# Hybrid layers: attention, selective scan, feed-forward, grouped-query attention and routed adapters

A Trainium2 kernel in raw Bass, and a series of changes to it. Each change is traced through the code, then its result is given.

The kernel runs a list of items (attention, feed-forward, selective scan, grouped-query attention, adapters, top-k feed-forward) over two batches, and each engine walks the same list in its own instruction stream. SP streams weight units through a ring and GpSimd splits them into high and low parts for three-term matmuls on the PE. In the scan, ACT makes the decay `m_dA`, GpSimd makes the input `m_u`, DVE scans pairs of states into four `m_h` slots and multiplies them by C into `m_hc`, and the PE sums the products in PSUM bank 7. Ordering between engines is by hand-placed semaphores: `did` issues and waits for completion, `go` only issues, `need` waits for another engine's next increment, `reuse` guards a buffer, and `claim` guards a PSUM bank.

## The inputs

The reference program's inputs, by name, type and shape:

~~~text
L0_attn_a_x: float32 [2, 512, 512]
L0_attn_a_w_q: float32 [512, 512]
L0_attn_a_w_k: float32 [512, 512]
L0_attn_a_w_v: float32 [512, 512]
L0_attn_a_w_o: float32 [512, 512]
L0_attn_b_W_in: float32 [2048, 512]
L0_attn_b_conv_w: float32 [1024, 4]
L0_attn_b_conv_b: float32 [1024]
L0_attn_b_W_x: float32 [64, 1024]
L0_attn_b_W_dt: float32 [1024, 32]
L0_attn_b_b_dt: float32 [1024]
L0_attn_b_A_log: float32 [1024, 16]
L0_attn_b_D: float32 [1024]
L0_attn_b_W_out: float32 [512, 1024]
L0_ffn_w_gate: float32 [1376, 512]
L0_ffn_b_gate: float32 [1376]
L0_ffn_w_up: float32 [1376, 512]
L0_ffn_b_up: float32 [1376]
L0_ffn_w_down: float32 [512, 1376]
L0_ffn_b_down: float32 [512]
L1_attn_a_wq: float32 [4096, 512]
L1_attn_a_wk: float32 [1024, 512]
L1_attn_a_wv: float32 [1024, 512]
L1_attn_a_wo: float32 [512, 4096]
L1_attn_b_w_gate: float32 [1376, 512]
L1_attn_b_w_up: float32 [1376, 512]
L1_attn_b_w_down: float32 [512, 1376]
L1_ffn_route_w: float32 [8, 512]
L1_ffn_A: float32 [8, 16, 512]
L1_ffn_Bw: float32 [8, 512, 16]
~~~

## The kernel

This version passes the check below. Parts that the changes do not touch are left out, as marked.

~~~python
from contextlib import ExitStack
import numpy as np
import concourse.bass as bass
from concourse import mybir
F32 = mybir.dt.float32
F32R = mybir.dt.float32r
I32 = mybir.dt.int32
BF16 = mybir.dt.bfloat16
ALU = mybir.AluOpType
ACT = mybir.ActivationFunctionType
AX = mybir.AxisListType
P = 128
B, L, H = 2, 512, 512
TT, HC = L // P, H // P
INTER = 1376
FK = -(-INTER // P)
D_IN, N_ST, R_DT, K_CONV = 1024, 16, 32, 4
DT = D_IN // P
A_HEADS, A_DK = 32, 16
G_KV, G_REP, G_HD = 8, 4, 128
GH = G_KV * G_REP
SYS, IMG = 35, 107
E, R_LORA = 8, 16
EW = E * R_LORA + E
A_TURN, A_VALUES = 3, 5
ARENA = 19300
TOPK = INTER // 2
TK_W = [512, 512, INTER - 1024]
LN_EPS, RMS_EPS = 1e-5, 1e-6
RING, RING_IN = 8, 4
HL = L // 2
QS = 8
# ... lines 33 to 42 left out
UNIT_AT = {n: i for i, n in enumerate(unit_names())}
def schedule():
    s = []
    def ffn(b):
        return [("ffn", b, k) for k in range(FK + 1)]
    def scan(b):
        return [("scan", b, half, i, q) for half in range(2) for i in range(DT) for q in range(N_ST // QS)]
    def back(b):
        return [("mback", b, i) for i in range(DT + 1)]
    def mix(a, c):
# ... lines 53 to 97 left out
def columns(widths):
    at, out = 0, {}
    for name, w in widths:
        out[name] = (at, at + w)
        at += w
    return out, at
CONST, CONST_W = columns([("ident", P), ("mask", P), ("key_scale", P), ("cos", L), ("sin", L), ("rev", E)])
SMALL, SMALL_W = columns([("b_gate", FK), ("b_up", FK), ("conv_w", DT * K_CONV), ("conv_b", DT), ("b_dt", DT), ("D", DT),
                          ("A_log", DT * N_ST), ("W_x", DT * 64), ("W_dt", D_IN), ("route_A", HC * (E * R_LORA + E)), ("Bw", H)])
SEMS = """const_in small_in bdown_in x_in x_out unit_in_0 unit_in_1 unit_in_2 unit_in_3
# ... lines 108 to 129 left out
def hybrid_layers(nc, x_d, units_d, const_d, small_d, bdown_d, out_d):
# ... lines 131 to 138 left out
    with ExitStack() as ctx:
        def sb(name, shape, dt=F32):
            return ctx.enter_context(nc.sbuf_tensor(name, shape, dt))
        s = {n: ctx.enter_context(nc.semaphore(n)) for n in SEMS}
# ... lines 143 to 169 left out
        cuts = {}
        def cut(stage, words, parts=1, dt=F32):
            at = cuts.get(stage, 0)
            cuts[stage] = at + words
            base, size = areas["rows" if stage in ("n", "l") else "stages"]
            assert cuts[stage] <= size, (stage, cuts[stage])
            t = nc.alloc_sbuf_tensor_at(f"{stage}_{at}", [P, words * 4 // mybir.dt.size(dt)], dt, offset=base + 4 * at, align_bytes=4)
            return t[:, :] if parts == 1 else t[:, :].rearrange("p (a c) -> p a c", a=parts)
        xn = cut("n", TT * H, TT)
# ... lines 179 to 185 left out
        a_sum, a_inv = cut("a", 16), cut("a", 8)
        m_xs = cut("m", DT * L, DT)
        cuts["m_front"] = cuts["m"]
        m_bc = cut("m", 2 * N_ST * HL, 2 * N_ST)
        m_e, m_l, m_v = cut("m", HL), cut("m", HL), cut("m", HL)
        m_dt, m_dtx = cut("m", 2 * HL, 2), cut("m", 2 * HL, 2)
        m_dA, m_u, m_hc = cut("m", 4 * HL, 4), cut("m", 4 * HL, 4), cut("m", 4 * HL, 4)
        m_h = cut("m", 4 * HL, 4)
        m_last = cut("m", DT * N_ST)
        m_pad = cut("m_front", 2 * 516, 2)
        m_acc = cut("m_front", 1024, 2)
# ... lines 197 to 223 left out
        l_whT = cut("l", L)
        l_eq, l_rank, l_hot = cut("l", TT * E, TT), cut("l", TT * E, TT), cut("l", TT * E, TT)
        l_max, l_first = cut("l", TT), cut("l", TT)
        ps = ctx.enter_context(nc.psum_tensor("ps", [P, 8, 512], F32))
        def col(name, lo=0, hi=None):
            a, b = (CONST if name in CONST else SMALL)[name]
            t = const if name in CONST else small
            return t[:, a + lo:(a + hi if hi is not None else b)]
        def across(ap, n):
            return ap.unsqueeze(ap.ndim).broadcast_to(list(ap.shape) + [n])
        ident = col("ident")
        stack_d = nc.dram_tensor("stack_scratch", (B, 2, 4, A_HEADS, A_DK, L), F32, kind="Internal").ap()
        bc_d = nc.dram_tensor("bc_scratch", (B, 2 * N_ST, L), F32, kind="Internal").ap()
        def counting(eng, step=None):
            made, seen, uses = {}, {}, {}
            def did(ins, sem=None):
                sem = step if sem is None else sem
                ins.then_inc(sem, 1)
                made[sem.name] = made.get(sem.name, 0) + 1
                eng.wait_ge(sem, made[sem.name])
            def go(ins, sem=None):
                sem = step if sem is None else sem
                ins.then_inc(sem, 1)
                made[sem.name] = made.get(sem.name, 0) + 1
            def need(sem, k=1):
                seen[sem.name] = seen.get(sem.name, 0) + k
                eng.wait_ge(sem, seen[sem.name])
            def reuse(name, sem, depth=1, step=1):
                uses[name] = uses.get(name, 0) + 1
                if uses[name] > depth:
                    eng.wait_ge(sem, step * (uses[name] - depth))
            def f_reuse():
                uses["f"] = uses.get("f", 0) + 1
                if uses["f"] > 2:
                    eng.wait_ge(s["unit_used"], down_units[uses["f"] - 3] + 1)
            def skip_f():
                uses["f"] = uses.get("f", 0) + 1
            return dict(did=did, go=go, need=need, reuse=reuse, f_reuse=f_reuse, skip_f=skip_f)
        block = ctx.enter_context(nc.Block())
        @block.sync
        def _(sp):
            c = counting(sp)
            sp.dma_start(const[:, :], const_d).then_inc(s["const_in"], 16)
            for b in range(B):
                sp.dma_start(x[:, b], x_d[b].rearrange("(t p) h -> p t h", p=P)).then_inc(s["x_in"], 16)
            sp.dma_start(small[:, :], small_d).then_inc(s["small_in"], 16)
            sp.dma_start(bdown[:, :], bdown_d.partition_broadcast(P)).then_inc(s["bdown_in"], 16)
            at = {"u": 0, "bc": 0}
            def load_units(upto):
                while at["u"] < min(upto, len(order)):
                    u = at["u"]
                    if u >= RING_IN:
                        sp.wait_ge(s["unit_split"], u - RING_IN + 1)
                    sp.dma_start(w_in[:, u % RING_IN], units_d[UNIT_AT[order[u]]]).then_inc(unit_in[u % RING_IN], 16)
                    at["u"] += 1
            def load_bc(b, half):
                for r in range(0, 2 * N_ST, 4):
                    sp.dma_start(m_bc[:, r:r + 4], bc_d[b, r:r + 4, half * HL:(half + 1) * HL].partition_broadcast(P))\
                        .then_inc(s["m_bc_in"], 16)
            for n, it in enumerate(items):
                nxt = first_unit[n] + len(item_units(it))
                b = it[1]
                if it[0] == "attn_qkv":
                    load_units(first_unit[n] + 2 * HC)
                    for qk in range(2):
                        for m in range(HC):
                            for part, sem, src in ((0, s["a_hi"], a_hi), (1, s["a_lo"], a_lo)):
                                c["need"](sem)
                                for r in range(2):
                                    slot = 2 * part + r if qk == 0 else 2 * r + part
                                    sp.dma_start(stack_d[b, qk, slot, 8 * m:8 * m + 8].rearrange("h r t -> (h r) t"), src[:, m % 2].bitcast(F32))\
                                        .then_inc(stack_out[m % 2], 16)
                    load_units(nxt)
                elif it[0] == "attn_heads":
                    for r in range(2):
                        sp.wait_ge(stack_out[r], 4 * 16 * HC * (b + 1))
                    for j in range(A_HEADS // 2):
                        c["reuse"]("stack", s["a_values"], 2, 2 * TT)
                        for qk, dst in ((0, a_q), (1, a_k)):
                            for h in range(2):
                                sp.dma_start(dst[64 * h:64 * h + 64, j % 2].bitcast(F32), stack_d[b, qk, :, 2 * j + h])\
                                    .then_inc(stack_in[j % 2], 16)
                elif it[0] == "mfront":
                    load_units(nxt)
                    c["need"](s["m_rows_kept"])
                    sp.dma_start(bc_d[b], m_ssmT[R_DT:R_DT + 2 * N_ST, :]).then_inc(s["m_bc_out"], 16)
                    sp.wait_ge(s["m_bc_out"], 16 * (b + 1))
                    load_bc(b, 0)
                elif it[0] == "scan" and it[2:] == (1, 0, 0):
                    load_units(first_unit[n] + RING_IN)
                    sp.wait_ge(s["m_hc"], (2 * b + 1) * DT * N_ST // 2)
                    load_bc(b, 1)
                    load_units(nxt)
                else:
                    load_units(nxt)
            for b in range(B):
                sp.wait_ge(s["x_added"], row_done[b])
                sp.dma_start(out_d[b].rearrange("(t p) h -> p t h", p=P), x[:, b]).then_inc(s["x_out"], 16)
            sp.wait_ge(s["x_out"], 16 * B)
        @block.gpsimd
        def _(pool):
            c = counting(pool)
            need = c["need"]
            at, ropes = {"u": 0}, {"all": 0, "q": 0}
            pool.wait_ge(s["const_in"], 16)
            def split_units(upto):
                while at["u"] < min(upto, len(order)):
                    u = at["u"]
                    raw, r = w_in[:, u % RING_IN], u % RING
                    pool.wait_ge(unit_in[u % RING_IN], 16 * (u // RING_IN + 1))
                    if u >= RING:
                        pool.wait_ge(s["unit_used"], u - RING + 1)
                    c["did"](nc.gpsimd.tensor_scalar(w_hi[:, r], raw, 1.0, 1.0, ALU.mult, ALU.mult), s["unit_hi"])
                    c["did"](nc.gpsimd.tensor_tensor(w_lo[:, r], raw, w_hi[:, r].bitcast(F32), ALU.subtract), s["unit_split"])
                    at["u"] += 1
            for n, it in enumerate(items):
                if it[0] == "scan":
                    _, b, half, i, q = it
                    split_units(min(first_unit[n] + RING - 1, first_unit[n] + 4))
                    if q == 0:
                        c["need"](s["m_dtx"])
                        if i == 0:
                            pool.wait_ge(s["m_bc_in"], 16 * (2 * N_ST // 4) * (2 * b + half + 1))
                    for st in range(q * QS, (q + 1) * QS, 2):
                        c["reuse"]("m_u", s["m_h"], 2, 2)
                        slot = st // 2 % 2 * 2
                        c["did"](nc.gpsimd.tensor_tensor(m_u[:, slot:slot + 2], m_dtx[:, i % 2].unsqueeze(1).broadcast_to([P, 2, HL]),
                                                      m_bc[:, st:st + 2], ALU.mult), s["m_u"])
                elif it[0] == "gqa":
                    names = item_units(it)
                    for k, name in enumerate(names):
                        if name[0] not in ("gk", "gq"):
                            continue
                        split_units(first_unit[n] + min(k + RING - 1, len(names)))
                        need(s["g_swap"], 2)
                        sw = g_sw[:, ropes["all"] % 2]
                        c["did"](nc.gpsimd.tensor_tensor(sw, sw, col("sin"), ALU.mult), s["g_rot"])
                        ropes["all"] += 1
                        if name[0] == "gq":
                            need(s["g_q_high"])
                            r = ropes["q"] % 2
                            c["did"](nc.gpsimd.tensor_tensor(g_q_lo[:, r], g_qk[:, r], g_q_hi[:, r].bitcast(F32), ALU.subtract), s["g_q_split"])
                            ropes["q"] += 1
                    split_units(first_unit[n] + len(names))
                else:
                    split_units(first_unit[n] + len(item_units(it)))
        @block.tensor
        def _(pe):
            c = counting(pe)
            need = c["need"]
            T = nc.tensor
            drains, drained = {}, {}
            at = {"u": 0, "owed": 0, "stacks": [0, 0]}
            def claim(bank, sem):
                if bank in drained:
                    pe.wait_ge(*drained[bank])
                drains[sem.name] = drains.get(sem.name, 0) + 1
                drained[bank] = (sem, drains[sem.name])
                return ps[:, bank]
            def mm(out, lhsT, rhs, start, stop, sem=None):
                ins = T.matmul(out, lhsT, rhs, start=start, stop=stop)
                if sem is not None:
                    ins.then_inc(sem, 1)
                elif at["owed"]:
                    ins.then_inc(s["unit_used"], at["owed"])
                    at["owed"] = 0
            def mm3(out, lhi, llo, rhi, rlo, start, stop, sem=None):
                mm(out, llo, rhi, start, False)
                mm(out, lhi, rlo, False, False)
                mm(out, lhi, rhi, False, stop, sem)
            def turn(out, in_, sem=None):
                ins = T.transpose(out, in_, ident)
                if sem is not None:
                    ins.then_inc(sem, 1)
            def unit(name, ahead=0):
                u = at["u"] + ahead
                assert order[u] == name, (order[u], name)
                pe.wait_ge(s["unit_split"], u + 1)
                return w_hi[:, u % RING], w_lo[:, u % RING]
            def release(k=1):
                at["u"] += k
                at["owed"] += k
            def project(bank_ap, name, b, sem):
                hi, lo = unit(name)
                for k in range(HC):
                    w = slice(k * P, (k + 1) * P)
                    mm3(bank_ap, hi[:, w], lo[:, w], hT_hi[:, b, k], hT_lo[:, b, k], k == 0, k == HC - 1,
                        sem if k == HC - 1 else None)
                release()
            def rows(bank_ap, names, src_hi, src_lo, t, width, sem):
                for k in range(HC):
                    hi, lo = unit(names[k], k)
                    w = slice(t * P, (t + 1) * P)
                    mm3(bank_ap[:, 0:width], src_hi[:, k, w], src_lo[:, k, w], hi[:, 0:width], lo[:, 0:width],
                        k == 0, k == HC - 1, sem if k == HC - 1 else None)
            def turn_tiles(src, turned, drain):
                for k in range(HC):
                    o = claim(k, drain)
                    for t in range(TT):
                        turn(o[:, t * P:(t + 1) * P], src[:, t, k * P:(k + 1) * P], turned if t == TT - 1 else None)
            def ln(b):
                need(s["ln_rows"], TT)
                turn_tiles(xn, s["ln_turned"], s["ln_lo"])
                need(s["ln_lo"], HC)
# ... lines 428 to 435 left out
            def attn_heads(b):
                steps = A_HEADS * TT
                for n in range(steps + A_VALUES):
                    if n < steps:
                        j, h, t = n // 8, n // 4 % 2, n % 4
                        if n % 8 == 0:
                            at["stacks"][j % 2] += 64
                            pe.wait_ge(stack_in[j % 2], at["stacks"][j % 2])
                        k = slice(64 * h, 64 * h + 64)
                        mm(claim(n % 4, s["a_exp"]), a_q[k, j % 2, t * P:(t + 1) * P], a_k[k, j % 2, :], True, True, s["a_scores"])
# ... lines 446 to 478 left out
            def ffn(b, k):
                if k < FK:
                    project(claim(4, s["f_gated"]), ("fg", k), b, s["f_gate"])
                    project(claim(5, s["f_mul"]), ("fu", k), b, s["f_up"])
                if k:
                    down(("fd", k - 1), k - 1, FK - 1, s["f_split"], s["f_acc"])
            def mfront(b):
                for i in range(DT):
                    project(claim(4 + i % 2, s["m_pad"]), ("mx", i), b, s["m_proj"])
                need(s["m_silu"], DT)
                claim(6, s["m_ssm_kept"])
                for t in range(TT):
                    for i in range(DT):
                        mm(ps[:, 6, t * 64:(t + 1) * 64], m_xs[:, i, t * P:(t + 1) * P], col("W_x", i * 64, (i + 1) * 64),
                           i == 0, i == DT - 1, s["m_ssm"] if (t, i) == (TT - 1, DT - 1) else None)
                need(s["m_rows"])
                o = claim(7, s["m_rows_kept"])
                for t in range(TT):
                    turn(o[0:64, t * P:(t + 1) * P], m_ssm[:, t], s["m_turned"] if t == TT - 1 else None)
                need(s["m_rows_kept"])
            def scan(b, half, i, q):
                def time_step(i):
                    mm(claim(6, s["m_dt_clip"])[:, 0:HL], col("W_dt", i * P, (i + 1) * P)[0:R_DT],
                       m_ssmT[0:R_DT, half * HL:(half + 1) * HL], True, True, s["m_dt_pre"])
                if (i, q) == (0, 0):
                    time_step(0)
                if q == 0:
                    claim(7, s["m_y_kept"])
                for st in range(q * QS, (q + 1) * QS, 2):
                    need(s["m_hc"])
                    slot = st // 2 % 2 * 2
                    mm(ps[:, 7], ident, m_hc[:, slot:slot + 2].rearrange("p a t -> p (a t)"), st == 0, st == N_ST - 2, s["m_y"])
                if q == 0 and i + 1 < DT:
                    time_step(i + 1)
            def mback(b, i):
                if i < DT:
                    project(claim(4 + i % 2, s["f_gated"]), ("mg", i), b, s["f_gate"])
                    drains[s["f_mul"].name] += 1
                if i:
                    down(("mo", i - 1), i - 1, DT - 1, s["f_split"], s["f_acc"])
            def gqa(b):
                for half in range(2):
                    for t in range(TT):
                        rows(claim(t, s["g_v_kept"]), [("gv", half * HC + k) for k in range(HC)], hT_hi[:, b], hT_lo[:, b], t, 512, s["g_v"])
                    release(HC)
                project(claim(3, s["g_cos"]), ("gk", 0), b, s["g_k"])
                project(claim(7, s["g_cos"]), ("gq", 0), b, s["g_q"])
                project(claim(7, s["g_cos"]), ("gq", 1), b, s["g_q"])
                need(s["g_v_kept"], 2 * TT)
                def scores(h):
                    g = h // G_REP % 2
                    need(s["g_q_split"])
                    if h % G_REP == 0:
                        need(s["g_k_split"])
                    drains["g_exp"] = drains.get("g_exp", 0) + 1
                    for t in range(TT):
                        bank, at_s = g_bank[t]
                        if t:
# ... lines 537 to 547 left out
                def turns(h, t):
                    need(s["g_p"])
                    o = claim(4 + t % 2, s["g_pT_act"] if t else s["g_pT_dve"])
                    for kt in range(t + 1):
                        turn(o[:, kt * P:(kt + 1) * P], g_p[t][:, kt * P:(kt + 1) * P], s["g_turned"] if kt == t else None)
# ... lines 553 to 559 left out
                def out_rows(g, tiles):
                    if 0 in tiles:
                        need(s["g_lo"], G_REP)
                    for t in tiles:
                        o = claim(g_out_bank[t], s["x_added"])
                        for r in range(G_REP):
                            hi, lo = unit(("go", g * G_REP + r), r)
                            w = slice(t * P, (t + 1) * P)
                            mm3(o, g_a_hi[:, r, w], g_a_lo[:, r, w], hi, lo, r == 0, r == G_REP - 1,
# ... lines 569 to 572 left out
                for h in range(GH):
                    if h % G_REP == 1 and h > 1:
                        out_rows(h // G_REP - 1, [TT - 1])
                    if (h + 2) % G_REP == 0 and h + 2 < GH:
                        project(claim(3, s["g_cos"]), ("gk", (h + 2) // G_REP), b, s["g_k"])
                    if h + 2 < GH:
# ... lines 579 to 583 left out
                    if h + 1 < GH:
                        scores(h + 1)
                    if h % G_REP == 0 and h:
                        out_rows(h // G_REP - 1, range(TT - 1))
                values(GH - 1)
                out_rows(G_KV - 1, range(TT))
            def lora(b):
                for t in range(TT):
                    o = claim(4 + t // 2, s["l_read"]) if t % 2 == 0 else ps[:, 4 + t // 2]
                    a, w = t % 2 * EW, slice(t * P, (t + 1) * P)
                    for k in range(HC):
                        mm3(o[:, a:a + EW], hT_hi[:, b, k, w], hT_lo[:, b, k, w], ra_hi[:, k * EW:(k + 1) * EW],
                            ra_lo[:, k * EW:(k + 1) * EW], k == 0, k == HC - 1, s["l_h"] if k == HC - 1 and t % 2 else None)
                need(s["l_wh"])
                o = claim(6, s["l_kept"])
# ... lines 599 to 626 left out
        def _(act):
            c = counting(act, s["act_step"])
            did, go, need, reuse = c["did"], c["go"], c["need"], c["reuse"]
            A = nc.scalar.activation
            heads_done = {"a": 0, "g": 0, "swap": 0, "counts": 0}
            def ln(b):
                need(s["ln_stat"])
                did(A(sd[:, :], mv[:, :, 1], ACT.Sqrt, bias=eps[:, 0:1]), s["ln_sqrt"])
                for k in range(HC):
                    need(s["ln_turned"])
                    did(A(hT_hi[:, b, k], ps[:, k], ACT.Copy), s["ln_hi"])
# ... lines 638 to 662 left out
            def attn_out(b):
                for k in range(HC):
                    need(s["o_turned"])
                    did(A(a_oT_hi[:, k], ps[:, k], ACT.Copy), s["o_hi"])
            def ffn(b, k):
                if k < FK:
                    need(s["f_gate"])
                    reuse("f_g", s["f_mul"])
                    did(A(f_g[:, :], ps[:, 4], ACT.Silu, bias=col("b_gate", k, k + 1)), s["f_gated"])
            def mfront(b):
# ... lines 673 to 684 left out
                did(A(m_ssmT[0:64, :], ps[0:64, 7], ACT.Copy), s["m_rows_kept"])
            def scan(b, half, i, q):
                def time_step(i):
                    need(s["m_dt_pre"])
                    reuse("m_e", s["m_dt_sub"])
                    bias = col("b_dt", i, i + 1)
                    did(A(m_e, ps[:, 6, 0:HL], ACT.Abs, bias=bias))
                    did(A(m_e, m_e, ACT.Exp, scale=-1.0), s["m_dt_exp"])
                    did(A(m_l, m_e, ACT.Ln, bias=1.0), s["m_dt_ln"])
                if (i, q) == (0, 0):
                    time_step(0)
                if q == 0:
                    need(s["m_dtx"])
                for st in range(q * QS, (q + 1) * QS):
                    reuse("m_dA", s["m_h"], 4)
                    did(A(m_dA[:, st % 4], m_dt[:, i % 2], ACT.Exp, scale=negA[:, i * N_ST + st:i * N_ST + st + 1]), s["m_dA"])
                if q == 0 and i + 1 < DT:
                    time_step(i + 1)
            def mback(b, i):
                if i < DT:
                    need(s["f_gate"])
                    reuse("f_g", s["f_mul"])
                    did(A(f_g[:, :], ps[:, 4 + i % 2], ACT.Silu), s["f_gated"])
            def gqa(b):
                for half in range(2):
                    for t in range(TT):
                        need(s["g_v"])
                        did(A(g_v[:, t, half * 512:(half + 1) * 512], ps[:, t], ACT.Copy), s["g_v_kept"])
                def swap(bank, sem):
                    need(sem)
                    reuse("g_sw", s["g_roped"], 2)
                    sw = g_sw[:, heads_done["swap"] % 2]
                    heads_done["swap"] += 1
                    did(A(sw[0:64, :], ps[64:128, bank], ACT.Copy), s["g_swap"])
                    did(A(sw[64:128, :], ps[0:64, bank], ACT.Copy), s["g_swap"])
# ... lines 720 to 727 left out
                def keep_turned(t):
                    act.wait_ge(s["g_turned"], heads_done["g"] * TT + t + 1)
                    if heads_done["g"]:
                        act.wait_ge(s["g_values"], heads_done["g"])
                    did(A(g_pT[:, 0:t + 1, t * P:(t + 1) * P], ps[:, 4 + t % 2, 0:(t + 1) * P].rearrange("p (a c) -> p a c", c=P),
                          ACT.Copy), s["g_pT_act"])
                def keep_values(h):
                    need(s["g_values"])
                    if h % G_REP == 0:
                        reuse("g_a_hi", s["g_out"], 1, TT)
                    did(A(g_a_hi[:, h % G_REP], ps[:, 6], ACT.Copy), s["g_hi"])
                swap(3, s["g_k"])
                swap(7, s["g_q"])
                swap(7, s["g_q"])
                for h in range(GH):
                    for t in range(TT):
                        exp(t)
                    if (h + 2) % G_REP == 0 and h + 2 < GH:
                        swap(3, s["g_k"])
                    if h + 2 < GH:
# ... lines 748 to 754 left out
            def lora(b):
                need(s["l_turned"])
                did(A(l_whT, ps[:, 6], ACT.Copy), s["l_kept"])
            def topk(b):
# ... lines 759 to 771 left out
                        act.wait_ge(s["k_count"], bit * 2 + (first + r + 1))
                heads_done["counts"] += 62
                for k in range(FK):
                    kp = min(P, INTER - k * P)
                    need(s["k_turned"])
                    c["f_reuse"]()
                    did(A(f_hi[0:kp, k % 2], ps[0:kp, 4 + k % 2], ACT.Copy), s["k_hi"])
            stages = dict(ln=ln, attn_qkv=attn_qkv, attn_heads=attn_heads, attn_out=attn_out, ffn=ffn, mfront=mfront,
                          scan=scan, mback=mback, gqa=gqa, lora=lora, topk=topk)
            act.wait_ge(s["small_in"], 16)
            act.wait_ge(s["eps_set"], 2)
            did(A(negA[:, :], col("A_log"), ACT.Exp), s["negA_exp"])
            act.wait_ge(s["consts_ready"], 1)
            for it in items:
                if it[0] in ("ffn", "mback"):
                    if it[2] < (FK if it[0] == "ffn" else DT):
                        c["skip_f"]()
                stages[it[0]](*it[1:])
        @block.vector
        def _(dve):
            c = counting(dve, s["dve_step"])
            did, go, need, reuse = c["did"], c["go"], c["need"], c["reuse"]
            V = nc.vector
            done = {"a": 0, "g": 0, "bits": 0, "swap": 0}
            def split(hi, lo, src, sem):
                did(V.tensor_copy(hi, src))
                did(V.tensor_tensor(lo, src, hi.bitcast(F32), ALU.subtract), sem)
            def add_rows(b, t, bank):
                did(V.tensor_tensor(x[:, b, t], x[:, b, t], ps[:, bank], ALU.add), s["x_added"])
            def ln(b):
                for t in range(TT):
                    did(V.bn_stats(stat[:, t], x[:, b, t]))
                    did(V.bn_aggr(mv[:, t], stat[:, t]), s["ln_stat"] if t == TT - 1 else None)
                need(s["ln_sqrt"])
                did(V.reciprocal(sd[:, :], sd[:, :]))
                for t in range(TT):
                    did(V.tensor_scalar(xn[:, t], x[:, b, t], mv[:, t, 0:1], sd[:, t:t + 1], ALU.subtract, ALU.mult), s["ln_rows"])
                for k in range(HC):
                    need(s["ln_hi"])
                    did(V.tensor_tensor(hT_lo[:, b, k], ps[:, k], hT_hi[:, b, k].bitcast(F32), ALU.subtract), s["ln_lo"])
            def attn_qkv(b):
                for m in range(2 * HC):
                    need(s["a_hi"])
                    reuse(f"a_lo{m % 2}", stack_out[m % 2], 1, 4 * 16)
                    did(V.tensor_tensor(a_lo[:, m % 2], ps[:, 4 + m % 2], a_hi[:, m % 2].bitcast(F32), ALU.subtract), s["a_lo"])
            def attn_heads(b):
                base = done["a"]
                steps = A_HEADS * TT
                for n in range(steps + A_VALUES + 1):
# ... lines 821 to 827 left out
                    m = n - A_TURN - 1
                    if 0 <= m < steps and m % 2 == 0:
                        dve.wait_ge(s["a_turned"], base + m + 1)
                        if base + m >= 3:
                            dve.wait_ge(s["a_values"], base + m - 2)
                        did(V.tensor_copy(a_pT[:, m % 3], ps[:, 4 + m % 2]), s["a_pT_dve"])
                    m = n - A_VALUES - 1
                    if m >= 0 and m % 8 == 7:
                        j = m // 8
                        dve.wait_ge(s["a_values"], base + m + 1)
# ... lines 838 to 843 left out
            def attn_out(b):
                for k in range(HC):
                    need(s["o_hi"])
                    did(V.tensor_tensor(a_oT_lo[:, k], ps[:, k], a_oT_hi[:, k].bitcast(F32), ALU.subtract), s["o_lo"])
                for t in range(TT):
                    need(s["a_out"])
                    add_rows(b, t, 4 + t % 2)
            def add_accumulators(b, acc):
                for t in range(TT):
                    need(acc)
                    add_rows(b, t, t)
            def ffn(b, k):
                if k == 0:
                    for t in range(TT):
                        did(V.tensor_tensor(x[:, b, t], x[:, b, t], bdown[:, :], ALU.add))
                if k < FK:
                    need(s["f_gated"])
                    need(s["f_up"])
                    did(V.scalar_tensor_tensor(f_s[:, :], ps[:, 5], col("b_up", k, k + 1), f_g[:, :], ALU.add, ALU.mult), s["f_mul"])
                    c["f_reuse"]()
                    split(f_hi[:, k % 2], f_lo[:, k % 2], f_s[:, :], s["f_split"])
                else:
                    add_accumulators(b, s["f_acc"])
            def mfront(b):
                did(V.memset(m_pad[:, :, 0:K_CONV - 1], 0.0), s["m_pad_zero"])
                for i in range(DT):
                    need(s["m_pad"])
                    if i >= 2:
                        dve.wait_ge(s["m_silu"], b * DT + i - 1)
                    acc = m_acc[:, i % 2]
                    w = [col("conv_w", i * K_CONV + j, i * K_CONV + j + 1) for j in range(K_CONV)]
                    did(V.tensor_scalar(acc, m_pad[:, i % 2, 0:L], w[0], col("conv_b", i, i + 1), ALU.mult, ALU.add))
                    for j in range(1, K_CONV):
                        did(V.scalar_tensor_tensor(acc, m_pad[:, i % 2, j:j + L], w[j], acc, ALU.mult, ALU.add),
                            s["m_conv"] if j == K_CONV - 1 else None)
                need(s["m_ssm"])
                did(V.tensor_copy(m_ssm, ps[:, 6, 0:TT * 64].rearrange("p (t f) -> p t f", t=TT)), s["m_ssm_kept"])
                did(V.tensor_tensor(m_sq, m_ssm, m_ssm, ALU.mult))
                parts = ((0, R_DT), (R_DT, R_DT + N_ST), (R_DT + N_ST, R_DT + 2 * N_ST))
                for k, (lo, hi) in enumerate(parts):
                    ms = m_rms[:, k * TT:(k + 1) * TT]
                    did(V.reduce_sum(ms, m_sq[:, :, lo:hi], AX.X))
                    did(V.tensor_scalar(ms, ms, 1.0 / (hi - lo), None, ALU.mult), s["m_rms_in"] if k == 2 else None)
                need(s["m_rms_sqrt"])
                did(V.reciprocal(m_rms, m_rms))
                for k, (lo, hi) in enumerate(parts):
                    did(V.tensor_tensor(m_ssm[:, :, lo:hi], m_ssm[:, :, lo:hi], across(m_rms[:, k * TT:(k + 1) * TT], hi - lo),
                                        ALU.mult), s["m_rows"] if k == 2 else None)
            def scan(b, half, i, q):
                tokens = slice(half * HL, (half + 1) * HL)
                def time_step(i):
                    need(s["m_dt_exp"])
                    dt = m_dt[:, i % 2]
                    did(V.tensor_scalar(m_v, m_e, 1.0, 1.0, ALU.add, ALU.subtract))
                    did(V.tensor_scalar(dt, ps[:, 6, 0:HL], col("b_dt", i, i + 1), 0.0, ALU.add, ALU.max), s["m_dt_clip"])
                    did(V.tensor_tensor(m_v, m_v, m_e, ALU.subtract))
                    need(s["m_dt_ln"])
                    did(V.tensor_tensor(m_v, m_l, m_v, ALU.subtract), s["m_dt_sub"])
                    did(V.tensor_tensor(dt, dt, m_v, ALU.add))
                    did(V.tensor_tensor(m_dtx[:, i % 2], dt, m_xs[:, i, tokens], ALU.mult), s["m_dtx"])
                if (i, q) == (0, 0):
                    time_step(0)
                for st in range(q * QS, (q + 1) * QS, 2):
                    slot = st // 2 % 2 * 2
                    need(s["m_u"])
                    for r in range(2):
                        need(s["m_dA"])
                        at = i * N_ST + st + r
                        did(V.tensor_tensor_scan(m_h[:, slot + r], m_dA[:, slot + r], m_u[:, slot + r],
                                                 m_last[:, at:at + 1] if half else 0.0, ALU.mult, ALU.add), s["m_h"])
                    reuse("m_hc", s["m_y"], 2)
                    did(V.tensor_tensor(m_hc[:, slot:slot + 2], m_h[:, slot:slot + 2], m_bc[:, N_ST + st:N_ST + st + 2], ALU.mult), s["m_hc"])
                    if half == 0:
                        at = i * N_ST + st
                        did(V.tensor_copy(m_last[:, at:at + 2].unsqueeze(2), m_h[:, slot:slot + 2, HL - 1:HL]))
                if q == 0 and i + 1 < DT:
                    time_step(i + 1)
                need(s["m_y"], QS // 2)
                if q == N_ST // QS - 1:
                    y = m_xs[:, i, tokens]
                    did(V.scalar_tensor_tensor(y, y, col("D", i, i + 1), ps[:, 7, 0:HL], ALU.mult, ALU.add))
                    did(V.tensor_tensor(y, y, ps[:, 7, HL:L], ALU.add), s["m_y_kept"])
            def mback(b, i):
                if i < DT:
                    need(s["f_gated"])
                    did(V.tensor_tensor(f_s[:, :], m_xs[:, i], f_g[:, :], ALU.mult), s["f_mul"])
                    c["f_reuse"]()
                    split(f_hi[:, i % 2], f_lo[:, i % 2], f_s[:, :], s["f_split"])
                else:
                    add_accumulators(b, s["f_acc"])
            def gqa(b):
                def rope(out, bank):
                    need(s["g_swap"], 2)
                    did(V.tensor_tensor(g_t1, ps[:, bank], col("cos"), ALU.mult), s["g_cos"])
                    need(s["g_rot"])
                    did(V.tensor_tensor(out, g_t1, g_sw[:, done["swap"] % 2], ALU.add), s["g_roped"])
                    done["swap"] += 1
                def rope_k(g):
                    rope(g_kk, 3)
                    k0, g = g_kk[:, 0:P], g % 2
                    did(V.tensor_copy(g_k0_hi[:, g], k0))
                    did(V.tensor_tensor(g_k0_lo[:, g], k0, g_k0_hi[:, g].bitcast(F32), ALU.subtract))
                    go(V.tensor_scalar(g_kk[:, 0:SYS], g_kk[:, 0:SYS], 0.5, None, ALU.mult))
                    did(V.tensor_scalar(g_kk[:, SYS:IMG], g_kk[:, SYS:IMG], 1.5, None, ALU.mult))
                    split(g_k_hi[:, g], g_k_lo[:, g], g_kk, s["g_k_split"])
                def rope_q(h):
                    reuse("g_qk", s["g_q_split"], 2)
                    rope(g_qk[:, h % 2], 7)
                    did(V.tensor_copy(g_q_hi[:, h % 2], g_qk[:, h % 2]), s["g_q_high"])
                def top(t, src=None):
                    bank, at_s = g_bank[t]
                    return V.reduce_max(g_max[:, t:t + 1], ps[:, bank, at_s:at_s + (t + 1) * P] if src is None else src, AX.X)
                def shifts(t):
                    pair = slice(t, t + 2)
                    did(V.tensor_scalar(g_sh[:, pair], g_max[:, pair], -G_HD ** -0.5, None, ALU.mult), s["g_shift"])
                def norms(t):
                    need(s["g_exp"], 2)
                    did(V.reciprocal(g_inv[:, t:t + 2], g_sum[:, t:t + 2]))
                    go(V.tensor_scalar(g_p[t], g_p[t], g_inv[:, t:t + 1], None, ALU.mult), s["g_p"])
                    go(V.tensor_scalar(g_p[t + 1], g_p[t + 1], g_inv[:, t + 1:t + 2], None, ALU.mult), s["g_p"])
                def keep_turned(t):
                    dve.wait_ge(s["g_turned"], done["g"] * TT + t + 1)
                    if done["g"]:
                        dve.wait_ge(s["g_values"], done["g"])
                    did(V.tensor_copy(g_pT[:, 0:t + 1, t * P:(t + 1) * P],
                                      ps[:, 4 + t % 2, 0:(t + 1) * P].rearrange("p (a c) -> p a c", c=P)), s["g_pT_dve"])
                def values_low(h):
                    need(s["g_hi"])
                    did(V.tensor_tensor(g_a_lo[:, h % G_REP], ps[:, 6], g_a_hi[:, h % G_REP].bitcast(F32), ALU.subtract), s["g_lo"])
                def add(t):
                    need(s["g_out"])
                    add_rows(b, t, g_out_bank[t])
# ... lines 976 to 978 left out
                for h in range(GH):
                    adds = h % G_REP == 1 and h > 1
                    need(s["g_scores"])
                    go(top(1))
                    did(V.tensor_tensor(g_s0, ps[:, 0, 0:P], col("key_scale"), ALU.mult))
                    did(V.tensor_tensor(g_s0, g_s0, col("mask"), ALU.add))
                    did(top(0, g_s0))
                    shifts(0)
                    if adds:
                        add(0)
                    need(s["g_scores"])
                    go(top(2))
                    need(s["g_scores"])
                    did(top(3))
                    shifts(2)
                    norms(0)
                    if adds:
                        add(1)
                    norms(2)
                    if adds:
                        add(2)
                        add(3)
                    if h:
                        values_low(h - 1)
                    keep_turned(0)
                    if (h + 2) % G_REP == 0 and h + 2 < GH:
                        rope_k((h + 2) // G_REP)
                    if h + 2 < GH:
# ... lines 1007 to 1009 left out
                for t in range(TT):
                    add(t)
            def lora(b):
                need(s["l_h"], 2)
# ... lines 1014 to 1041 left out
                    def step(ins, k):
                        ins.then_inc(s["k_bits"], 1)
                        dve.wait_ge(s["k_bits"], bit * per + (base + k + 1))
# ... lines 1045 to 1101 left out
    def out_tile(m, rows):
        part = np.zeros((P, H), np.float32)
        part[:rows.shape[0]] = rows
        return part.T.reshape(HC, P, P).transpose(1, 0, 2).reshape(P, HC * P)
    def in_rows(cols):
        part = np.zeros((P, 512), np.float32)
        part[:cols.shape[1], :cols.shape[0]] = cols.T
        return part
# ... lines 1110 to 1129 left out
    def put(name, v):
        c[:, slice(*CONST[name])] = v
# ... lines 1132 to 1144 left out
    def put(name, v):
        a, b = SMALL[name]
        c[:v.shape[0], a:b] = v.reshape(v.shape[0], -1)
    def by_tile(v, n):
        pad = np.zeros((n * P,) + v.shape[1:], np.float32)
        pad[:v.shape[0]] = v
        return pad.reshape((n, P) + v.shape[1:]).swapaxes(0, 1)
# ... lines 1152 to 1164 left out
def kernel(**inputs):
# ... lines 1166 to 1176 left out
    args = [nc.dram_tensor(n, a.shape, mybir.dt.from_np(a.dtype), kind="ExternalInput").ap() for n, a in arrays.items()]
    out = nc.dram_tensor("out", (B, L, H), F32, kind="ExternalOutput").ap()
# ... lines 1179 to 1182 left out
~~~

## The check

Each version is built for the chip and then run in the instruction-level simulator with its race detector on. The run must end, and the outputs must be finite and agree with the reference within bounds. A version can fail by a data race (a PSUM bank conflict among them), a semaphore race, a deadlock, NaN or inf, wrong values, a read of memory that it has not written, or a refusal by the build. The simulator fills memory that was never written with NaN and refuses most reads of bytes that still belong to an earlier tile.

## Change 1, to the kernel above

~~~diff
--- before.py
+++ after.py
@@ -245,6 +245,9 @@
                 sem = step if sem is None else sem
                 ins.then_inc(sem, 1)
                 made[sem.name] = made.get(sem.name, 0) + 1
+            def own(sem, back):
+                if made.get(sem.name, 0) > back:
+                    eng.wait_ge(sem, made[sem.name] - back)
             def need(sem, k=1):
                 seen[sem.name] = seen.get(sem.name, 0) + k
                 eng.wait_ge(sem, seen[sem.name])
@@ -258,7 +261,7 @@
                     eng.wait_ge(s["unit_used"], down_units[uses["f"] - 3] + 1)
             def skip_f():
                 uses["f"] = uses.get("f", 0) + 1
-            return dict(did=did, go=go, need=need, reuse=reuse, f_reuse=f_reuse, skip_f=skip_f)
+            return dict(did=did, go=go, own=own, need=need, reuse=reuse, f_reuse=f_reuse, skip_f=skip_f)
         block = ctx.enter_context(nc.Block())
         @block.sync
         def _(sp):
@@ -793,6 +796,7 @@
             did, go, need, reuse = c["did"], c["go"], c["need"], c["reuse"]
             V = nc.vector
             done = {"a": 0, "g": 0, "bits": 0, "swap": 0}
+            own, held = c["own"], []
             def split(hi, lo, src, sem):
                 did(V.tensor_copy(hi, src))
                 did(V.tensor_tensor(lo, src, hi.bitcast(F32), ALU.subtract), sem)
@@ -891,38 +895,57 @@
                                         ALU.mult), s["m_rows"] if k == 2 else None)
             def scan(b, half, i, q):
                 tokens = slice(half * HL, (half + 1) * HL)
-                def time_step(i):
+                def time_step_1(i):
                     need(s["m_dt_exp"])
+                    go(V.tensor_scalar(m_dt[:, i % 2], ps[:, 6, 0:HL], col("b_dt", i, i + 1), 0.0, ALU.add, ALU.max), s["m_dt_clip"])
+                    did(V.tensor_scalar(m_v, m_e, 1.0, 1.0, ALU.add, ALU.subtract))
+                    did(V.tensor_tensor(m_v, m_v, m_e, ALU.subtract))
+                def time_step_2(i):
                     dt = m_dt[:, i % 2]
-                    did(V.tensor_scalar(m_v, m_e, 1.0, 1.0, ALU.add, ALU.subtract))
-                    did(V.tensor_scalar(dt, ps[:, 6, 0:HL], col("b_dt", i, i + 1), 0.0, ALU.add, ALU.max), s["m_dt_clip"])
-                    did(V.tensor_tensor(m_v, m_v, m_e, ALU.subtract))
                     need(s["m_dt_ln"])
                     did(V.tensor_tensor(m_v, m_l, m_v, ALU.subtract), s["m_dt_sub"])
                     did(V.tensor_tensor(dt, dt, m_v, ALU.add))
                     did(V.tensor_tensor(m_dtx[:, i % 2], dt, m_xs[:, i, tokens], ALU.mult), s["m_dtx"])
+                def skip():
+                    pi, ptokens = held.pop()
+                    y = m_xs[:, pi, ptokens]
+                    need(s["m_y"], N_ST // 2)
+                    did(V.scalar_tensor_tensor(y, y, col("D", pi, pi + 1), ps[:, 7, 0:HL], ALU.mult, ALU.add))
+                    did(V.tensor_tensor(y, y, ps[:, 7, HL:L], ALU.add), s["m_y_kept"])
+                def times_c(st):
+                    slot = st // 2 % 2 * 2
+                    reuse("m_hc", s["m_y"], 2)
+                    own(s["m_h"], 0 if st == (q + 1) * QS - 2 else 2)
+                    if half == 0:
+                        at = i * N_ST + st
+                        go(V.tensor_copy(m_last[:, at:at + 2].unsqueeze(2), m_h[:, slot:slot + 2, HL - 1:HL]))
+                    go(V.tensor_tensor(m_hc[:, slot:slot + 2], m_h[:, slot:slot + 2], m_bc[:, N_ST + st:N_ST + st + 2], ALU.mult), s["m_hc"])
                 if (i, q) == (0, 0):
-                    time_step(0)
+                    time_step_1(0)
+                    time_step_2(0)
                 for st in range(q * QS, (q + 1) * QS, 2):
                     slot = st // 2 % 2 * 2
                     need(s["m_u"])
+                    own(s["m_hc"], 1 if st > q * QS else 0)
                     for r in range(2):
                         need(s["m_dA"])
                         at = i * N_ST + st + r
-                        did(V.tensor_tensor_scan(m_h[:, slot + r], m_dA[:, slot + r], m_u[:, slot + r],
-                                                 m_last[:, at:at + 1] if half else 0.0, ALU.mult, ALU.add), s["m_h"])
-                    reuse("m_hc", s["m_y"], 2)
-                    did(V.tensor_tensor(m_hc[:, slot:slot + 2], m_h[:, slot:slot + 2], m_bc[:, N_ST + st:N_ST + st + 2], ALU.mult), s["m_hc"])
-                    if half == 0:
-                        at = i * N_ST + st
-                        did(V.tensor_copy(m_last[:, at:at + 2].unsqueeze(2), m_h[:, slot:slot + 2, HL - 1:HL]))
+                        go(V.tensor_tensor_scan(m_h[:, slot + r], m_dA[:, slot + r], m_u[:, slot + r],
+                                                m_last[:, at:at + 1] if half else 0.0, ALU.mult, ALU.add), s["m_h"])
+                    if held:
+                        skip()
+                    if st > q * QS:
+                        times_c(st - 2)
+                    if st == q * QS + 2 and q == 1 and i + 1 < DT:
+                        time_step_2(i + 1)
                 if q == 0 and i + 1 < DT:
-                    time_step(i + 1)
-                need(s["m_y"], QS // 2)
+                    time_step_1(i + 1)
+                times_c((q + 1) * QS - 2)
+                own(s["m_hc"], 0)
                 if q == N_ST // QS - 1:
-                    y = m_xs[:, i, tokens]
-                    did(V.scalar_tensor_tensor(y, y, col("D", i, i + 1), ps[:, 7, 0:HL], ALU.mult, ALU.add))
-                    did(V.tensor_tensor(y, y, ps[:, 7, HL:L], ALU.add), s["m_y_kept"])
+                    held.append((i, tokens))
+                    if (half, i) == (1, DT - 1):
+                        skip()
             def mback(b, i):
                 if i < DT:
                     need(s["f_gated"])
~~~

The change splits time_step on the vector engine into time_step_1 and time_step_2, defers times_c and skip behind later scans, and replaces most did waits with go and own. Two things are to be checked: whether the PE's time_step(i + 1) can run without the m_hc increment that follows time_step_1(i + 1), and whether own(s["m_hc"], ...) covers the last reads of the m_h slot being overwritten.

`time_step_1(i + 1)` stands after the `q == 0` loop and opens with `need(s["m_dt_exp"])`. ACT gives that increment after `need(s["m_dt_pre"])`, and the PE gives `m_dt_pre` in `time_step(i + 1)`, behind four `need(s["m_hc"])`. By then DVE has issued `times_c` for states 0, 2 and 4, so `m_hc` reaches 3. The fourth comes from `times_c((q + 1) * QS - 2)`, behind `time_step_1`. DVE, ACT and PE wait in a circle.

The scans of state 4 come before that point, and there the slots are at fault first. At `st` 2, `times_c(0)` issues a `tensor_copy` that reads `m_h[:, 0:2]` and a product that is `m_hc` increment 1. At `st` 4 the slot is 0 again; `own(s["m_hc"], 1)` tests 1 > 1 and emits no wait.

`need(s["m_u"])` and `need(s["m_dA"])` carry only GpSimd's and ACT's waits for `m_h` 2 and 1, which are the scans of states 0 and 1. No wait orders the scan's write of `m_h[:, 0]` after the copy's read, so the two race in the first scan item.

Verdict: it fails with a data race.

Result: the version failed with a data race.

~~~text
RaceCondition: Single-core race (core 0)
WRITE(m_17152_74) without proper synchronization with prior op READ(m_17152_74) which is DVE instruction #925, but this WRITE is only synchronized with DVE instructions through #922.
Prior Instruction I-29065 : DVE TensorCopy wait:S[m_h]>=2 out=[dt.float32@m_18176_75_set:[[128, 128], [1, 2]]] in=[dt.float32@m_17152_74_set+255:[[1024, 128], [256, 2]]]  update:S[dve_step]++1
[cut]
~~~

## Change 2, to the kernel above

~~~diff
--- before.py
+++ after.py
@@ -245,6 +245,9 @@
                 sem = step if sem is None else sem
                 ins.then_inc(sem, 1)
                 made[sem.name] = made.get(sem.name, 0) + 1
+            def own(sem, back):
+                if made.get(sem.name, 0) > back:
+                    eng.wait_ge(sem, made[sem.name] - back)
             def need(sem, k=1):
                 seen[sem.name] = seen.get(sem.name, 0) + k
                 eng.wait_ge(sem, seen[sem.name])
@@ -258,7 +261,7 @@
                     eng.wait_ge(s["unit_used"], down_units[uses["f"] - 3] + 1)
             def skip_f():
                 uses["f"] = uses.get("f", 0) + 1
-            return dict(did=did, go=go, need=need, reuse=reuse, f_reuse=f_reuse, skip_f=skip_f)
+            return dict(did=did, go=go, own=own, need=need, reuse=reuse, f_reuse=f_reuse, skip_f=skip_f)
         block = ctx.enter_context(nc.Block())
         @block.sync
         def _(sp):
@@ -503,13 +506,13 @@
                 if (i, q) == (0, 0):
                     time_step(0)
                 if q == 0:
+                    if i + 1 < DT:
+                        time_step(i + 1)
                     claim(7, s["m_y_kept"])
                 for st in range(q * QS, (q + 1) * QS, 2):
                     need(s["m_hc"])
                     slot = st // 2 % 2 * 2
                     mm(ps[:, 7], ident, m_hc[:, slot:slot + 2].rearrange("p a t -> p (a t)"), st == 0, st == N_ST - 2, s["m_y"])
-                if q == 0 and i + 1 < DT:
-                    time_step(i + 1)
             def mback(b, i):
                 if i < DT:
                     project(claim(4 + i % 2, s["f_gated"]), ("mg", i), b, s["f_gate"])
@@ -793,6 +796,7 @@
             did, go, need, reuse = c["did"], c["go"], c["need"], c["reuse"]
             V = nc.vector
             done = {"a": 0, "g": 0, "bits": 0, "swap": 0}
+            own, held = c["own"], []
             def split(hi, lo, src, sem):
                 did(V.tensor_copy(hi, src))
                 did(V.tensor_tensor(lo, src, hi.bitcast(F32), ALU.subtract), sem)
@@ -891,38 +895,57 @@
                                         ALU.mult), s["m_rows"] if k == 2 else None)
             def scan(b, half, i, q):
                 tokens = slice(half * HL, (half + 1) * HL)
-                def time_step(i):
+                def time_step_1(i):
                     need(s["m_dt_exp"])
+                    go(V.tensor_scalar(m_dt[:, i % 2], ps[:, 6, 0:HL], col("b_dt", i, i + 1), 0.0, ALU.add, ALU.max), s["m_dt_clip"])
+                    did(V.tensor_scalar(m_v, m_e, 1.0, 1.0, ALU.add, ALU.subtract))
+                    did(V.tensor_tensor(m_v, m_v, m_e, ALU.subtract))
+                def time_step_2(i):
                     dt = m_dt[:, i % 2]
-                    did(V.tensor_scalar(m_v, m_e, 1.0, 1.0, ALU.add, ALU.subtract))
-                    did(V.tensor_scalar(dt, ps[:, 6, 0:HL], col("b_dt", i, i + 1), 0.0, ALU.add, ALU.max), s["m_dt_clip"])
-                    did(V.tensor_tensor(m_v, m_v, m_e, ALU.subtract))
                     need(s["m_dt_ln"])
                     did(V.tensor_tensor(m_v, m_l, m_v, ALU.subtract), s["m_dt_sub"])
                     did(V.tensor_tensor(dt, dt, m_v, ALU.add))
                     did(V.tensor_tensor(m_dtx[:, i % 2], dt, m_xs[:, i, tokens], ALU.mult), s["m_dtx"])
+                def skip():
+                    pi, ptokens = held.pop()
+                    y = m_xs[:, pi, ptokens]
+                    need(s["m_y"], N_ST // 2)
+                    did(V.scalar_tensor_tensor(y, y, col("D", pi, pi + 1), ps[:, 7, 0:HL], ALU.mult, ALU.add))
+                    did(V.tensor_tensor(y, y, ps[:, 7, HL:L], ALU.add), s["m_y_kept"])
+                def times_c(st):
+                    slot = st // 2 % 2 * 2
+                    reuse("m_hc", s["m_y"], 2)
+                    own(s["m_h"], 0 if st == (q + 1) * QS - 2 else 1)
+                    if half == 0:
+                        at = i * N_ST + st
+                        go(V.tensor_copy(m_last[:, at:at + 2].unsqueeze(2), m_h[:, slot:slot + 2, HL - 1:HL]))
+                    go(V.tensor_tensor(m_hc[:, slot:slot + 2], m_h[:, slot:slot + 2], m_bc[:, N_ST + st:N_ST + st + 2], ALU.mult), s["m_hc"])
                 if (i, q) == (0, 0):
-                    time_step(0)
+                    time_step_1(0)
+                    time_step_2(0)
                 for st in range(q * QS, (q + 1) * QS, 2):
                     slot = st // 2 % 2 * 2
                     need(s["m_u"])
+                    own(s["m_hc"], 0)
                     for r in range(2):
                         need(s["m_dA"])
                         at = i * N_ST + st + r
-                        did(V.tensor_tensor_scan(m_h[:, slot + r], m_dA[:, slot + r], m_u[:, slot + r],
-                                                 m_last[:, at:at + 1] if half else 0.0, ALU.mult, ALU.add), s["m_h"])
-                    reuse("m_hc", s["m_y"], 2)
-                    did(V.tensor_tensor(m_hc[:, slot:slot + 2], m_h[:, slot:slot + 2], m_bc[:, N_ST + st:N_ST + st + 2], ALU.mult), s["m_hc"])
-                    if half == 0:
-                        at = i * N_ST + st
-                        did(V.tensor_copy(m_last[:, at:at + 2].unsqueeze(2), m_h[:, slot:slot + 2, HL - 1:HL]))
+                        go(V.tensor_tensor_scan(m_h[:, slot + r], m_dA[:, slot + r], m_u[:, slot + r],
+                                                m_last[:, at:at + 1] if half else 0.0, ALU.mult, ALU.add), s["m_h"])
+                    if held:
+                        skip()
+                    if st > q * QS:
+                        times_c(st - 2)
+                    if st == q * QS + 2 and q == 1 and i + 1 < DT:
+                        time_step_2(i + 1)
                 if q == 0 and i + 1 < DT:
-                    time_step(i + 1)
-                need(s["m_y"], QS // 2)
+                    time_step_1(i + 1)
+                times_c((q + 1) * QS - 2)
+                own(s["m_hc"], 0)
                 if q == N_ST // QS - 1:
-                    y = m_xs[:, i, tokens]
-                    did(V.scalar_tensor_tensor(y, y, col("D", i, i + 1), ps[:, 7, 0:HL], ALU.mult, ALU.add))
-                    did(V.tensor_tensor(y, y, ps[:, 7, HL:L], ALU.add), s["m_y_kept"])
+                    held.append((i, tokens))
+                    if (half, i) == (1, DT - 1):
+                        skip()
             def mback(b, i):
                 if i < DT:
                     need(s["f_gated"])
~~~

The change splits and defers the vector engine's scan work behind go and own waits, and issues the PE's time_step(i + 1) before claim(7, s["m_y_kept"]). Two things are to be checked: whether every wait in time_step_1, skip and claim is met by work that does not itself wait on it, and whether own(s["m_h"], ...) in times_c covers both scans whose m_h slots it reads.

The PE issues `time_step(i + 1)` before any `need(s["m_hc"])` of the same `i`, and its `claim(6, s["m_dt_clip"])` waits for the clip of step `i`, which DVE issues before the scans of `i`. ACT gives `m_dt_exp` after eight exponentials that look back four scans, and its `reuse("m_e", s["m_dt_sub"])` looks back to `time_step_2(i)`. So `time_step_1(i + 1)` does not depend on the fourth `m_hc`, which DVE still owes. `skip` needs eight `m_y` of the previous `i`, whose eight `m_hc` were issued before that item ended. `claim(7, s["m_y_kept"])` waits for `skip`, which DVE reaches after two scans. No circle closes.

At `st` 2 four scans are issued, and `own(s["m_h"], 1)` waits for 3; `times_c(0)` reads the slots of increments 1 and 2. The last `times_c` of an item waits for every scan.

At `st` 4 `own(s["m_hc"], 0)` waits for the product of `times_c(0)`. The `m_last` copy precedes that product on a queue that the Trainium skill's PSUM page calls strict FIFO, so both readers finish before slot 0 is rewritten.

Verdict: it passes the check.

Result: the version passed the check.

## Change 3, on top of change 2

~~~diff
--- before.py
+++ after.py
@@ -926,20 +926,20 @@
                 for st in range(q * QS, (q + 1) * QS, 2):
                     slot = st // 2 % 2 * 2
                     need(s["m_u"])
-                    own(s["m_hc"], 0)
                     for r in range(2):
                         need(s["m_dA"])
                         at = i * N_ST + st + r
                         go(V.tensor_tensor_scan(m_h[:, slot + r], m_dA[:, slot + r], m_u[:, slot + r],
                                                 m_last[:, at:at + 1] if half else 0.0, ALU.mult, ALU.add), s["m_h"])
-                    if held:
-                        skip()
-                    if st > q * QS:
-                        times_c(st - 2)
-                    if st == q * QS + 2 and q == 1 and i + 1 < DT:
-                        time_step_2(i + 1)
-                if q == 0 and i + 1 < DT:
-                    time_step_1(i + 1)
+                        if r == 0 and held:
+                            skip()
+                        if r == 0 and st > q * QS:
+                            times_c(st - 2)
+                    if q == 1 and i + 1 < DT:
+                        if st == QS:
+                            time_step_1(i + 1)
+                        elif st == QS + 4:
+                            time_step_2(i + 1)
                 times_c((q + 1) * QS - 2)
                 own(s["m_hc"], 0)
                 if q == N_ST // QS - 1:
~~~

The change drops the own(s["m_hc"], 0) wait before each pair of scans, moves skip and times_c between the two scans, and moves time_step_1 into q == 1. Two things are to be checked: whether own(s["m_h"], 1) covers both scans that times_c(st - 2) reads, and whether the m_hc product and m_last copy finish reading an m_h slot before a scan rewrites it.

`times_c(st - 2)` now runs after the first scan of `st`. At `st` 2 three scans are issued, so `own(s["m_h"], 1)` waits for `m_h` 2. The reads of `m_h[:, 0:2]` need increments 1 and 2, the scans of states 0 and 1. Both are covered.

`times_c(0)` issues the `m_last` copy, then the product that is `m_hc` increment 1, both reading slots 0 and 1. The scan of state 3 follows into slot 3. At `st` 4 the slot is `4 // 2 % 2 * 2` = 0, and the first scan writes `m_h[:, 0]`. Before it stand only `need(s["m_u"])` and `need(s["m_dA"])`. GpSimd's third pair waited for `m_h` 2 and ACT's fifth exponential for `m_h` 1, so both reach back only to the scans of states 0 and 1. `time_step_1` and its `did` waits belong to `q == 1`, and `held` is empty.

No wait orders that write after the copy's read, so the detector finds a race. The Trainium skill's VectorE page reports stale data for a write followed by a read; this pair is the reverse, so the rule broken is the detector's.

Verdict: it fails with a data race.

Result: the version failed with a data race.

~~~text
RaceCondition: Single-core race (core 0)
WRITE(m_17152_74) without proper synchronization with prior op READ(m_17152_74) which is DVE instruction #924, but this WRITE is only synchronized with DVE instructions through #922.
Prior Instruction I-29063 : DVE TensorCopy wait:S[m_h]>=2 out=[dt.float32@m_18176_75_set:[[128, 128], [1, 2]]] in=[dt.float32@m_17152_74_set+255:[[1024, 128], [256, 2]]]  update:S[dve_step]++1
[cut]
~~~

## Change 4, on top of change 2

~~~diff
--- before.py
+++ after.py
@@ -915,7 +915,7 @@
                 def times_c(st):
                     slot = st // 2 % 2 * 2
                     reuse("m_hc", s["m_y"], 2)
-                    own(s["m_h"], 0 if st == (q + 1) * QS - 2 else 1)
+                    own(s["m_h"], 0 if st == (q + 1) * QS - 2 else 2)
                     if half == 0:
                         at = i * N_ST + st
                         go(V.tensor_copy(m_last[:, at:at + 2].unsqueeze(2), m_h[:, slot:slot + 2, HL - 1:HL]))
@@ -932,14 +932,15 @@
                         at = i * N_ST + st + r
                         go(V.tensor_tensor_scan(m_h[:, slot + r], m_dA[:, slot + r], m_u[:, slot + r],
                                                 m_last[:, at:at + 1] if half else 0.0, ALU.mult, ALU.add), s["m_h"])
-                    if held:
-                        skip()
-                    if st > q * QS:
-                        times_c(st - 2)
-                    if st == q * QS + 2 and q == 1 and i + 1 < DT:
-                        time_step_2(i + 1)
-                if q == 0 and i + 1 < DT:
-                    time_step_1(i + 1)
+                        if r == 0 and held:
+                            skip()
+                        if r == 0 and st > q * QS:
+                            times_c(st - 2)
+                    if q == 1 and i + 1 < DT:
+                        if st == QS:
+                            time_step_1(i + 1)
+                        elif st == QS + 4:
+                            time_step_2(i + 1)
                 times_c((q + 1) * QS - 2)
                 own(s["m_hc"], 0)
                 if q == N_ST // QS - 1:
~~~

The change moves skip and times_c between the two scans of a pair, sets the own(s["m_h"], ...) distance to 2, and moves time_step_1 into q == 1. Two things are to be checked: whether time_step_1(i + 1) and time_step_2(i + 1) still give ACT and the PE m_dt_clip and m_dtx without a circular wait, and whether times_c(st - 2) reads m_h only after both its scans complete.

The PE issues `time_step(i + 1)` at `q == 0` in front of `claim(7, s["m_y_kept"])`. ACT runs its own `time_step(i + 1)` behind the exponentials of `q == 0`, and its one wait on DVE there is for `m_dt_sub` of step `i`. DVE asks for the results at `q == 1`, after the pairs of scans that start at states 8 and 12. `m_dt_clip` is next awaited by `claim(6, s["m_dt_clip"])` in the following `i`, and `m_dtx` by GpSimd and ACT there. Each producer stands ahead of its waiter, so no circle closes.

`times_c(0)` runs at `st` 2 after one scan of that pair, with three `m_h` increments issued. `own(s["m_h"], 2)` therefore waits for `m_h` 1, the scan of state 0 into slot 0. The `m_last` copy reads column `HL - 1` of slots 0 and 1, and slot 1 is written by increment 2. The third `m_dA` and the second `m_u` are within their `reuse` depths and add no wait on `m_h`.

The read of slot 1 is unordered against its scan: a race. The Trainium skill's VectorE page says one intervening Vector instruction removes the stale read it measured, and the scan of state 2 intervenes, so the rule broken is the detector's.

Verdict: it fails with a data race.

Result: the version failed with a data race.

~~~text
RaceCondition: Single-core race (core 0)
READ(m_17152_74) without proper synchronization with prior op WRITE(m_17152_74) which is DVE instruction #922, but this READ is only synchronized with DVE instructions through #921.
Prior Instruction I-29058 : DVE TensorScalarPtr wait:S[m_dA]>=2 out=[dt.float32@m_17152_74_set+256:[[1024, 128], [1, 256]]] in=[dt.float32@m_14080_71_set+256:[[1024, 128], [1, 256]], 0, dt.float32@m_15104_72_set+256:[[1024, 128], [1, 256]]] op0=AluOpType.mult reverse0=False op1=AluOpType.add reverse1=False apply_transpose=False is_tensor_scalar_addr=False is_scalar_tensor_tensor=True is_tensor_tensor_scan=True negate_second_output=False  update:S[m_h]++1
[cut]
~~~
